# A change to a kernel

A Trainium2 kernel in raw Bass. Each change is traced through the code before it is run; then its result is given, and at the end why.

## The inputs

From the reference program:

~~~python
kernel_name = 'mk_flamingo_gated_d1_seqx_r8_6d6b5d'
~~~

The reference program's inputs, by name, type and shape:

~~~text
x: float32 [4, 256, 256]
ctx_1024: float32 [4, 256, 128]
g_xattn: float32 [1]
g_ffn: float32 [1]
L0_xattn_Wq: float32 [128, 128]
L0_xattn_bq: float32 [128]
L0_xattn_Wk: float32 [128, 128]
L0_xattn_bk: float32 [128]
L0_ffn_rw1: float32 [256, 128]
L0_ffn_rw2: float32 [128, 8]
L0_ffn_w1: float32 [8, 256, 1024]
L0_ffn_b1: float32 [8, 1024]
L0_ffn_w2: float32 [8, 1024, 256]
L0_ffn_b2: float32 [8, 256]
~~~

## The kernel

This version passes the check below. Parts that the changes do not touch are left out, as marked.

~~~python
import concourse.bass as bass
from concourse import mybir
from contextlib import ExitStack
P = 128
B, L, D = 4, 256, 256
C = 128
TOK = B * L
T = TOK // P
N_EXP, HID, TOPK = 8, 1024, 2
DC = D // P
HC = HID // P
RH = 128
EPS = 1e-5
BLOCKS = (TOPK * TOK + N_EXP + N_EXP * (P - 1)) // P
SLOTS = 1 << (BLOCKS * P - 1).bit_length()
ROWS_X = 1 + TOK + N_EXP
ZERO_TOKEN = 1 + TOK
SECOND = 2 * TOK
ROWS_Y = SECOND + TOK + 1
SKIP = 8 * TOK
# ... lines 21 to 25 left out
CAT = 2 * N_EXP + 1
PARTS_A, PARTS_B = (0, 0, 0, 1, 1, 2), (0, 1, 2, 0, 1, 0)
KCAT = len(PARTS_A) * CAT
# ... lines 29 to 35 left out
C_DUM = C_TOK + TOPK * T
# ... lines 37 to 40 left out
def flamingo_moe_kernel(nc, x, ctx_in, g_x, g_f, Wq, bq, Wk, bk, rw1, rw2, w1, b1, w2, b2, consts, out):
    F32, F16, BF16, I32 = mybir.dt.float32, mybir.dt.float16, mybir.dt.bfloat16, mybir.dt.int32
# ... lines 43 to 46 left out
    with ctx:
        def sb(name, shape, dt):
            return ctx.enter_context(nc.sbuf_tensor(name, shape, dt))
        def sem(name):
            return ctx.enter_context(nc.semaphore(name))
        x_table = nc.dram_tensor("x_table", [ROWS_X, 2 * D], F16, kind="Internal").ap()
        y_table = nc.dram_tensor("y_table", [ROWS_Y, D], F32, kind="Internal").ap()
        w_table = nc.dram_tensor("w_table", [ROWS_Y, 1], F32, kind="Internal").ap()
        w_hi = sb("w_hi", [P, QUARTERS, QW], F16)
# ... lines 56 to 63 left out
        w1f_hi = [w1f[:, u, 0, :].bitcast(F16).rearrange("p (d n) -> p d n", d=DC) for u in range(2)]
# ... lines 65 to 71 left out
        cfT = sb("cfT", [P, TOK], F32)
        qT = sb("qT", [P, TOK], F32)
        kT = sb("kT", [P, TOK], F32)
        prob = sb("prob", [P, 2, 2, L], F32)
        probT = sb("probT", [P, 2, 2, L], F32)
        lnT = sb("lnT", [P, 2, 2, L], F32)
        split = [v[:, :].bitcast(F16).rearrange("p (u j n) -> p u j n", u=2, j=2)[:, u]
                 for v in (cfT, probT[:, :, :, :].rearrange("p a b n -> p (a b n)")) for u in range(2)]
# ... lines 80 to 86 stand in the diff
            lnx_flat[:, 2 * D * b:2 * D * b + 2 * D].rearrange("p (c n) -> p c n", c=2) for b in (2, 3)]
        diag = qT[:, :].rearrange("p (b j n) -> p b j n", b=B, j=2)
        cf_flat = cf[:, :, :].rearrange("p t n -> p (t n)")
# ... lines 90 to 96 left out
        cb = sb("cb", [KCAT, D], F32)
# ... lines 98 to 111 left out
        ident16 = sb("ident16", [P, P], F16)
        identb = sb("identb", [P, P], BF16)
        upper16 = sb("upper16", [P, P], F16)
        ones16 = sb("ones16", [P, P], F16)
        iota16 = sb("iota16", [P, P], F16)
        col0 = sb("col0", [P, P], F16)
        te = [P, T, N_EXP]
        TE = T * N_EXP
        wprod = qT[:, 4 * L - 4 * TE:4 * L - 2 * TE].rearrange("p (k t e) -> p k t e", k=TOPK, t=T)
        dcat = qT[:, 4 * L - 2 * TE:4 * L].rearrange("p (k t e) -> p k t e", k=TOPK, t=T)
        elg = sb("elg", te, F32)
        top = sb("top", [P, TOPK, T], F32)
        E16 = sb("E16", [P, TOPK, T, N_EXP], F16)
        M16 = sb("M16", [P, 2 * T - 1, N_EXP], F16)
        tot = sb("tot", [P, TOPK, N_EXP], F32)
# ... lines 127 to 130 left out
        dumb = sb("dumb", [P, N_EXP], F16)
        oh = lnT[:, :, :, :].rearrange("p a b n -> p (a b n)").bitcast(F16)
        REST = BLOCKS - N_EXP
        oh_first = oh[:, 0:TOPK * TE].rearrange("p (k t e) -> p k t e", k=TOPK, t=T)
        oh_rest = lnx_flat[:, 6 * D:7 * D].bitcast(F16)[:, 0:TOPK * T * REST].rearrange("p (k n) -> p k n", n=REST)
        Etok = sb("Etok", [P, TOPK, T, N_EXP], F16)
        ltok = sb("ltok", [P, TOPK, T], F32)
        ohr = prob[:, :, :, :].rearrange("p a b n -> p (a b n)").bitcast(F16).rearrange(
            "p (k n) -> p k n", n=P)
        eb = sb("eb", [P, BLOCKS], I32)
# ... lines 141 to 148 left out
        held_v = sb("held_v", [P, 1], F32)
        warm = sb("warm", [P, 3], F32)
        z = sb("z", [P, T], F32)
        wk = sb("wk", [P, TOPK, T], F32)
        act_f = sb("act_f", [P, TOPK, N_EXP], F32)
        cat = sb("cat", [P, T, CAT], F32)
        catT = kT[:, 0:4 * P].bitcast(BF16)[0:KCAT, :]
        cb_rest, cat_rest = qT[0:KCAT, 0:D], qT[:, 0:T * CAT].rearrange("p (t e) -> p t e", t=T)
        cb_parts = [qT[0:KCAT, D + P * n:D + P * n + P].bitcast(BF16) for n in range(3)]
        cb_wide = qT[0:KCAT, D + 3 * P:D + 5 * P].bitcast(BF16)
        cb_split = cb_wide[:, 0:D]
        cat_split = lnx_flat[:, 4 * D:4 * D + T * KCAT // 2].bitcast(BF16).rearrange("p (t e) -> p t e", t=T)
        zeros = lnx_flat[:, 7 * D:8 * D]
        owner = prob[:, :, :, :].rearrange("p a b n -> p (a b n)").bitcast(F16).rearrange("p (u t n) -> p u t n", u=2, t=T)
# ... lines 163 to 165 left out
        xg = probT[:, :, :, :].rearrange("p a b n -> p (a b n)").bitcast(F16).rearrange(
            "p (u n) -> p u n", u=4)
        xT = cfT[:, 0:2 * D].bitcast(F16).rearrange("p (u n) -> p u n", u=2)
        h_hi = cf[:, :, :].rearrange("p t n -> p (t n)").bitcast(F16).rearrange(
# ... lines 170 to 172 left out
        ysb = lnx_flat[:, 0:4 * D].rearrange("p (u n) -> p u n", u=4)
        yw_hi = [ysb[:, 2 + u, 0:P].bitcast(F16) for u in range(2)]
        yw_lo = [ysb[:, 2 + u, P:D].bitcast(BF16) for u in range(2)]
        bank = [ctx.enter_context(nc.psum_tensor(f"bank{i}", [P, 512], F32)) for i in range(8)]
# ... lines 177 to 181 left out
        pick = scratch[:, at:at + TOPK * T].rearrange("p (k t) -> p k t", k=TOPK)
        slot, r_i = [scratch[:, at + n * TOPK * T:at + (n + 1) * TOPK * T].bitcast(I32) for n in (1, 2)]
        r_f = scratch[:, at + 3 * TOPK * T:at + 4 * TOPK * T]
# ... lines 185 to 191 stand in the diff
        thr = cst[:, C_THR:C_THR + N_EXP]
        eend = cst[:, C_END:C_END + N_EXP]
        iota_b = cst[:, C_BLK:C_BLK + BLOCKS]
        tokp1 = cst[:, C_TOK:C_TOK + TOPK * T].rearrange("p (k t) -> p k t", k=TOPK)
        dcode = cst[:, C_DUM:C_DUM + N_EXP]
        tile_base = cst[:, C_TILE:C_TILE + T]
        in_part = [cst[0:KCAT, C_PART + n:C_PART + n + 1] for n in range(3)]
        in_cst, in_ctx, in_wqk, in_bqk, in_gate = [
            sem(n) for n in ("in_cst", "in_ctx", "in_wqk", "in_bqk", "in_gate")]
        in_x = [sem("in_x0"), sem("in_x1")]
        in_router, in_bias = sem("in_router"), sem("in_bias")
        in_w = [sem(f"in_w{r}") for r in range(RING)]
        hi_ready, lo_pool, lo_dve = sem("hi_ready"), sem("lo_pool"), sem("lo_dve")
        v_step = sem("v_step")
        small_ready, zero_ready, zero_sent = sem("small_ready"), sem("zero_ready"), sem("zero_sent")
        filler_ready = sem("filler_ready")
        var_ready, std_ready = sem("var_ready"), sem("std_ready")
        tg_ready = sem("tg_ready")
        tr_w, tr_ctx = sem("tr_w"), sem("tr_ctx")
        wT_ready, ctxT_a, ctxT_v = sem("wT_ready"), sem("ctxT_a"), sem("ctxT_v")
        q_done, k_done, q_ready, k_ready = sem("q_done"), sem("k_done"), sem("q_ready"), sem("k_ready")
        rinv_ready = sem("rinv_ready")
        energy, max_ready, exp_ready, prob_ready = sem("energy"), sem("max_ready"), sem("exp_ready"), sem("prob_ready")
        tr_ln, tr_p, probT_ready = sem("tr_ln"), sem("tr_p"), sem("probT_ready")
        lnT_v, lnT_a = sem("lnT_v"), sem("lnT_a")
        mixed, x2_ready, xn_ready = sem("mixed"), sem("x2_ready"), sem("xn_ready")
        tr_xn, xnT_ready, xnT_v, rh_done, rh_ready, logits = sem("tr_xn"), sem("xnT_ready"), sem("xnT_v"), sem("rh_done"), sem("rh_ready"), sem("logits")
        high_ready, split_ready = sem("high_ready"), sem("split_ready")
        table_sent = [sem("table_sent0"), sem("table_sent1")]
        choice_ready, counted, onehot_ready, rest_ready, codes_done, index_ready, eb_ready = [
            sem(n) for n in ("choice_ready", "counted", "onehot_ready", "rest_ready", "codes_done", "index_ready",
                             "eb_ready")]
        yidx_ready = sem("yidx_ready")
        elg_ready, hh_ready, hi_pool = sem("elg_ready"), sem("hh_ready"), sem("hi_pool")
        w1_fetched = [sem("w1_fetched0"), sem("w1_fetched1")]
        gcol_ready, ycol_ready = sem("gcol_ready"), sem("ycol_ready")
        gathered = [sem(f"gathered{s}") for s in range(4)]
        used_ready = sem("used_ready")
        scattered = [sem(f"scattered{s}") for s in range(4)]
        tr_x, xT_ready, h_done, gelu_done, h_ready, y_done, y_ready = [
            sem(n) for n in ("tr_x", "xT_ready", "h_done", "gelu_done", "h_ready", "y_done", "y_ready")]
# ... lines 233 to 238 stand in the diff
        first_scaled, first_added, both_added, all_added = [
            sem(n) for n in ("first_scaled", "first_added", "both_added", "all_added")]
        in_y = [[sem(f"in_y{k}_{q}") for q in range(T // 2)] for k in range(TOPK)]
# ... lines 242 to 257 left out
        JN = BLOCKS // 2
        LEAST = (TOPK * TOK + N_EXP + P - 1) // P
        LEAST_LAST, LEAST_ODD = (LEAST - 1) // 2, LEAST // 2
        def count(engine, col, least, most):
            return engine.value_load(used_i[0:1, col:col + 1], min_val=0, max_val=most - least) + least
        def last_pair(engine):
            return count(engine, 0, LEAST_LAST, JN - 1)
        def odd_blocks(engine):
            return count(engine, 1, LEAST_ODD, JN)
        def used_blocks(engine):
            return count(engine, 2, LEAST, BLOCKS)
        OUT_BANK = (2, 3, 6, 7)
        FOUR = 4
        NS = N_EXP
        JS = NS // 2
        def static(i):
            return isinstance(i, int) and i < NS
# ... lines 275 to 294 left out
        def _(sp):
            sp.dma_start(cst[:, :], consts).then_inc(in_cst, 16)
            sp.dma_start(cf[:, :, :], ctx_in.rearrange("b (p j) c -> p b j c", p=P)).then_inc(in_ctx, 16)
            for h in range(2):
                sp.dma_start(xs[:, 4 * h:4 * h + 4, :],
                             x[2 * h:2 * h + 2, :, :].rearrange("b (p j) n -> p b j n", p=P)).then_inc(in_x[h], 16)
            sp.dma_start(b1r, b1.rearrange("e (c p) -> (e c) p", p=P)).then_inc(in_bias, 16)
            sp.dma_start(rw1_s[:, :, :], rw1.rearrange("(d p) n -> p d n", p=P)).then_inc(in_router, 16)
            sp.dma_start(rw2_s[:, :], rw2).then_inc(in_router, 16)
            for q in range(QUARTERS):
                if q >= RING:
                    sp.wait_ge(*high_done(q - RING))
                    sp.wait_ge(*low_done(q - RING))
                if q == 16:
                    sp.wait_ge(gathered[0], 16)
# ... lines 310 to 316 left out
                sp.dma_start(dst, src).then_inc(in_w[q % RING], 16)
            sp.wait_ge(zero_ready, 2)
            for g in range(len(PARTS_B)):
                sp.dma_start(cb[CAT * g + N_EXP:CAT * g + 2 * N_EXP, :], b2).then_inc(in_cb, 16)
            def fetch_w1(j, u):
                e = sp.value_load(eb[0:1, bass.ds(2 * j + u, 1)], min_val=0, max_val=N_EXP - 1)
                if not isinstance(j, int) or j > JS:
                    sp.wait_ge(h_done, 4 * j + 2 * u - 2)
                for h in range(2):
                    sp.dma_start(w1f[:, u, h, :].bitcast(I32).unsqueeze(1),
                                 w1_words[h][:, bass.ds(e, 1), 0:QW]).then_inc(w1_fetched[u], 16)
            sp.wait_ge(eb_ready, 1)
            wait_weights(sp, QUARTERS - 3)
            fetch_w1(JS, 0)
# ... lines 331 to 339 stand in the diff
                sp.dma_start(cb[CAT * g:CAT * g + N_EXP, :],
                             y_table[ZERO_TOKEN:ZERO_TOKEN + N_EXP, :]).then_inc(in_cb, 16)
            with sp.Fori(JS + 3, JN - 1) as j:
                with sp.If(j < jl):
                    for u in range(2):
                        fetch_w1(j, u)
            for u in range(2):
                fetch_w1(jl, u)
            wait_weights(sp, QUARTERS - 1)
# ... lines 349 to 355 stand in the diff
            for q in range(T // 2):
                sp.wait_ge(out_ready, q + 1)
                sp.dma_start(out.rearrange("b (p j) n -> p b j n", p=P)[:, q, :, :],
                             y_in[:, 2 * q:2 * q + 2, :]).then_inc(out_sent, 16)
            sp.wait_ge(out_sent, 16 * (T // 2))
        @block.gpsimd
        def _(pool):
            wait = pool.wait_ge
            def lows(a, b):
                for q in range(a, b):
                    if by_dve(q):
                        continue
                    wait(*high_done(q))
# ... lines 369 to 372 left out
            def own(a, b):
                for q in range(a, b):
                    wait(in_w[q % RING], 16 * (q // RING + 1))
                    nc.gpsimd.tensor_copy(w_hi[:, q, :], stage[:, q % RING, :]).then_inc(hi_pool, 1)
                    lows(q, q + 1)
            def token_low(b):
                wait(high_ready, b + 1)
# ... lines 380 to 384 left out
            def gather(i, u):
# ... lines 386 to 388 left out
                else:
                    nc.gpsimd.tensor_copy(gcol[:, s:s + 1], gidx[:, bass.ds(i, 1)]).then_inc(gcol_ready, 1)
                    wait(gcol_ready, i - NS + 1)
                    hold(NS + 2 + u)
                    rows = gcol[:, s:s + 1]
                nc.gpsimd.indirect_dma_start(
                    out=xg[:, s, :], out_offset=None, in_=x_table,
                    in_offset=bass.IndirectOffsetOnAxis(ap=rows, axis=0)).then_inc(gathered[s], 16)
            def refill(i, u, freed, landed):
                wait(tr_x, freed + 1)
                wait(gathered[xg_slot(i, u)], landed)
                gather(i, u)
            def put(i, u):
# ... lines 402 to 404 left out
                else:
                    nc.gpsimd.tensor_copy(ycol[:, u:u + 1], yidx[:, bass.ds(i, 1)]).then_inc(ycol_ready, 1)
                    wait(ycol_ready, i - NS + 1)
                    rows = ycol[:, u:u + 1]
                wait(y_ready, i + 1)
                hold(i if static(i) else NS + u)
                nc.gpsimd.indirect_dma_start(
                    out=y_table, out_offset=bass.IndirectOffsetOnAxis(ap=rows, axis=0),
# ... lines 413 to 420 left out
            wait(index_ready, 1)
            wait(zero_sent, 32)
            for u in range(2):
                wait(table_sent[u], 32)
# ... lines 425 to 431 left out
            wait(yidx_ready, 1)
# ... lines 433 to 439 left out
            wait(index_ready, 2)
# ... lines 441 to 445 left out
            def pair(j):
                for u in range(2):
                    refill(2 * j + 2 + u, u, 2 * j + u, 16 * (j - 1))
                    put(2 * j - 2 + u, u)
            pool.wait_ge(used_ready, 1)
            jl, odd, used = last_pair(pool), odd_blocks(pool), used_blocks(pool)
            pair(JS)
            nc.gpsimd.memset(zeros, 0.0).then_inc(zeros_ready, 1)
            nc.gpsimd.memset(w_slot[:, :], 0.0).then_inc(zeros_ready, 1)
# ... lines 455 to 471 stand in the diff
                    out=w_slot[:, u:u + 1], out_offset=None, in_=w_table,
                    in_offset=bass.IndirectOffsetOnAxis(ap=last_row[:, u:u + 1], axis=0), bounds_check=ROWS_Y - 1,
                    oob_is_err=False).then_inc(in_w_slot, 16)
            pair(JS + 3)
            for u in range(2):
                nc.gpsimd.indirect_dma_start(
                    out=y_table, out_offset=bass.IndirectOffsetOnAxis(ap=last_row[:, u:u + 1], axis=0),
                    in_=zeros, in_offset=None, bounds_check=ROWS_Y - 1, oob_is_err=False).then_inc(zeros_sent, 16)
            with pool.Fori(JS + 4, JN - 1) as j:
                with pool.If(j < jl):
                    pair(j)
            put(2 * jl - 2, 0)
            with pool.If(2 * jl + 1 < used):
                put(2 * jl - 1, 1)
            for q in range(T // 2):
                wait(first_scaled, q + 1)
# ... lines 488 to 490 left out
        def _(act):
# ... lines 492 to 497 left out
                    act.wait_ge(in_w[q % RING], 16 * (q // RING + 1))
                    nc.scalar.activation(w_hi[:, q, :], stage[:, q % RING, :], ACT.Copy).then_inc(hi_ready, 1)
# ... lines 500 to 505 stand in the diff
                                 bank[2][:, :].rearrange("c (b j p) -> c b j p", b=2, j=2), ACT.Copy).then_inc(ctxT_a, 1)
            def project(h):
# ... lines 508 to 611 left out
            def gelu_half(i, u, e, half):
                act.wait_ge(h_done, 2 * i + half + 1)
                for c in range(4):
                    cc = 4 * half + c
                    bias = b1T[:, e * HC + cc:e * HC + cc + 1] if isinstance(e, int) else b1T[:, bass.ds(e * HC + cc, 1)]
                    h = bank[(0 if u == 0 else 6) + half][:, c * P:c * P + P]
                    last = nc.scalar.activation(h, h, ACT.Gelu, bias=bias)
# ... lines 619 to 625 stand in the diff
                                     ACT.Copy).then_inc(hh_ready, 1)
            at_half = (16, 17, 18, 20, 21, 22, 23, 24, 25, 27, 28, 29, 30, 31, 32, 32, 32)
            for i in range(NS):
                for half in range(2):
                    gelu_half(i, i % 2, i, half)
                    hidden_high(i, i % 2, half)
# ... lines 632 to 651 stand in the diff
                act.wait_ge(scattered[2 + u], 32)
                nc.scalar.activation(yw_hi[u], bank[4 + u][:, 0:D], ACT.Copy, scale=w_slot[:, u:u + 1]).then_inc(high_y[u], 1)
            def scale_first(q):
                act.wait_ge(in_y[0][q], 16)
                for t in (2 * q, 2 * q + 1):
                    last = nc.scalar.activation(y_in[:, t, :], y_in[:, t, :], ACT.Copy, scale=wk[:, 0, t:t + 1])
# ... lines 658 to 676 stand in the diff
            def step(ins):
                steps[0] += 1
                ins.then_inc(v_step, 1)
# ... lines 680 to 686 left out
            nc.vector.memset(zrow, 0.0).then_inc(zero_ready, 1)
# ... lines 688 to 696 left out
            nc.vector.tensor_copy(identb[:, :], ident)
# ... lines 698 to 741 left out
                    last = nc.vector.bn_aggr(mv2[:, t, :], bns2[:, t, :])
                last.then_inc(var_ready, 1)
            def second_norm(b):
# ... lines 745 to 750 stand in the diff
                    nc.vector.scalar_tensor_tensor(out=lnx[:, t, :], in0=xs[:, t, :], scalar=mv2[:, t, 0:1],
                                                   in1=inverse[:, t % 2:t % 2 + 1].broadcast_to([P, D]),
                                                   op0=ALU.subtract, op1=ALU.mult).then_inc(xn_ready, 1)
# ... lines 754 to 793 left out
            dve.wait_ge(logits, B)
            lg = bank[1][:, 0:T * N_EXP].rearrange("p (t e) -> p t e", t=T)
            for k in range(TOPK):
# ... lines 797 to 809 left out
            kte = [P, TOPK, T * N_EXP]
# ... lines 811 to 828 left out
            for k in range(0, TOPK * T, FOUR):
# ... lines 830 to 842 left out
            kb = [P, TOPK * T, REST]
            def scatter_rows(a, b, c, spare):
                nc.vector.tensor_scalar(spare, c, 0.0, float(SKIP), ALU.is_equal, ALU.mult)
                step(nc.vector.tensor_scalar(yt2[:, a:b], c, 0.0, float(SECOND), ALU.is_lt, ALU.mult))
                step(nc.vector.tensor_tensor(out=spare, in0=spare, in1=yt2[:, a:b], op=ALU.add))
                step(nc.vector.tensor_tensor(out=yidx[:, a:b], in0=spare, in1=gidx[:, a:b], op=ALU.add))
            def counts_of_choices():
                nc.vector.tensor_reduce(out=tot[:, :, :],
                                        in_=bank[5][:, 0:P].rearrange("p (k t e) -> p k e t", k=TOPK, t=T),
# ... lines 852 to 866 left out
            def rest_of_blocks(spare):
                starts = spare[:, 0:N_EXP]
                rslot, blk_i = [spare[:, TOPK * T * n:TOPK * T * (n + 1)].bitcast(I32) for n in (1, 2)]
                slotb = spare[:, TE:2 * TE].rearrange("p (t e) -> p t e", t=T)
                rprod = spare[:, 2 * TE:4 * TE].rearrange("p (k t e) -> p k t e", k=TOPK, t=T)
                same = bank[5][:, D:D + TOPK * T * REST].rearrange("p (k n) -> p k n", n=REST)
# ... lines 873 to 889 left out
            def experts_of_blocks(spare):
# ... lines 891 to 899 left out
                nc.vector.tensor_scalar(eb[:, :], found, float(N_EXP - 1), None, ALU.min).then_inc(eb_ready, 1)
            def used_counts(spare):
# ... lines 902 to 904 left out
                used = ((0, P + LEAST_LAST * 2 * P, 2 * P), (1, LEAST_ODD * 2 * P, 2 * P), (2, LEAST * P, P))
                for n, least, size in used:
# ... lines 907 to 910 left out
                for n, least, size in used:
                    last = nc.vector.tensor_scalar(used_i[:, n:n + 1], whole[:, n:n + 1], size.bit_length() - 1, None,
                                                   ALU.logical_shift_right)
                last.then_inc(used_ready, 1)
            def rest_of_indices(spare):
# ... lines 916 to 921 left out
                nc.vector.tensor_copy(held_v[:, :], spare[:, 0:1]).then_inc(index_ready, 1)
            def xT_copy(i, u):
                dve.wait_ge(tr_x, i + 1)
                if not isinstance(i, int) or i > 1:
                    dve.wait_ge(h_done, 2 * i - 2)
                nc.vector.tensor_copy(xT[:, u, :].bitcast(I32),
                                      bank[2 + u][:, 0:D].bitcast(I32)).then_inc(xT_ready, 1)
            def hidden_of(u, half):
                return bank[(0 if u == 0 else 6) + half][:, :].rearrange("p (c n) -> p c n", n=P)
            def hidden_low(i, u, half):
                cs = slice(4 * half, 4 * half + 4)
# ... lines 933 to 944 stand in the diff
                nc.vector.tensor_copy(ysb[:, y_slot(i, u), :], bank[4 + u][:, 0:D]).then_inc(y_ready, 1)
            wp2 = wprod.rearrange("p k t e -> p k (t e)")
            def weights_of_choices():
# ... lines 948 to 951 left out
                                             in1=elg[:, :, :].rearrange("p t e -> p (t e)").unsqueeze(1).broadcast_to(kte),
                                             op=ALU.mult))
                step(nc.vector.tensor_reduce(out=wk[:, :, :], in_=wprod, axis=X, op=ALU.add))
# ... lines 955 to 960 stand in the diff
                step(nc.vector.tensor_tensor(out=dcat[:, k, :, :], in0=e_bc(act_f[:, k, :]), in1=E16[:, k, :, :],
                                             op=ALU.subtract))
                step(nc.vector.tensor_tensor(out=dcat[:, k, :, :], in0=dcat[:, k, :, :], in1=t_bc(wk[:, k, :]),
                                             op=ALU.mult))
                step(nc.vector.tensor_tensor(out=wprod[:, k, :, :], in0=e_bc(act_f[:, k, :]), in1=t_bc(wk[:, k, :]),
                                             op=ALU.mult))
            def constant_sum():
# ... lines 968 to 970 left out
                nc.vector.tensor_tensor(out=cat[:, :, N_EXP:2 * N_EXP], in0=wprod[:, 0, :, :], in1=wprod[:, 1, :, :],
                                        op=ALU.add).then_inc(cat_ready, 1)
            def cat_parts():
                dve.wait_ge(cat_ready, 1)
                part = [cat_split[:, :, CAT * g:CAT * (g + 1)] for g in range(len(PARTS_A))]
# ... lines 976 to 978 left out
                nc.vector.tensor_tensor(out=part[5], in0=cat_rest, in1=part[3], op=ALU.subtract).then_inc(cat_split_ready, 1)
                nc.vector.tensor_copy(part[1], part[0]).then_inc(cat_split_ready, 1)
                nc.vector.tensor_copy(part[2], part[0]).then_inc(cat_split_ready, 1)
                nc.vector.tensor_copy(part[4], part[3]).then_inc(cat_split_ready, 1)
            def constant_parts():
# ... lines 984 to 988 left out
            def constant_choice():
# ... lines 990 to 995 left out
            def owners(u, b):
                step(nc.vector.tensor_copy(last_token[:, u:u + 1], gidx[:, bass.ds(b, 1)]))
                step(nc.vector.tensor_scalar(tile_of[u], tile_base, last_token[:, u:u + 1], 0.5, ALU.add, ALU.mult))
                for t in range(0, T, FOUR):
                    nc.vector.tensor_tensor(out=owner[:, u, t:t + FOUR, :], in0=iota16[:, :].unsqueeze(1).broadcast_to(kf),
                                            in1=tile_of[u][:, t:t + FOUR].unsqueeze(2).broadcast_to(kf),
                                            op=ALU.is_equal).then_inc(owner_ready, 1)
# ... lines 1003 to 1012 left out
            hidden_low(0, 0, 0)
            ahead = {0: (15,), 1: (18,), 2: (19,), 3: (22,), 4: (25,), 5: (26,), 6: (30,)}
            behind = {0: (17,), 2: (21,), 3: (24,), 5: (28, 29), 6: (31,)}
            for i in range(NS - 1):
# ... lines 1017 to 1019 left out
                hidden_low(i, u, 1)
                xT_copy(i + 2, u)
                if i == 1:
                    rest_of_starts(aside[u])
                elif i == 2:
                    rest_of_blocks(aside[u])
                elif i == 3:
                    rest_of_indices(aside[u])
                elif i == 4:
                    experts_of_blocks(aside[u])
                    used_counts(aside[u])
                for q in behind.get(i, ()):
                    low(q)
                hidden_low(i + 1, 1 - u, 0)
# ... lines 1034 to 1060 stand in the diff
            def low_of_y(u):
                dve.wait_ge(high_y[u], 1)
                nc.vector.scalar_tensor_tensor(out=yw_lo[u], in0=bank[4 + u][:, 0:D], scalar=w_slot[:, u:u + 1], in1=yw_hi[u],
                                               op0=ALU.mult, op1=ALU.subtract).then_inc(low_y[u], 1)
            def add_second(q):
                dve.wait_ge(first_added, q + 1)
                dve.wait_ge(in_y[1][q], 16)
                for t in (2 * q, 2 * q + 1):
# ... lines 1069 to 1099 stand in the diff
            e_bank = [1, 2, 0, 7]
            def keep_busy(n, b, data):
                for _ in range(n):
# ... lines 1103 to 1107 left out
            for a in range(2):
                last = tr(bank[0][:, C * a:C * a + C], wqk[:, a, :], ident)
            last.then_inc(tr_w, 1)
            pe.wait_ge(in_ctx, 16)
            for h in range(2):
                for t in range(4):
                    last = tr(bank[1 + h][:, P * t:P * t + P], cf[:, 4 * h + t, :], ident)
# ... lines 1115 to 1130 left out
            def lnT_tr(b):
# ... lines 1132 to 1139 left out
                for c in range(2):
                    for j in range(2):
                        last = tr(o[:, L * c + P * j:L * c + P * j + P], xs[:, 2 * b + j, P * c:P * c + P], ident)
# ... lines 1143 to 1161 left out
            def xnT_tr(b):
                pe.wait_ge(xn_ready, 2 * b + 2)
                for c in range(2):
                    for j in range(2):
                        last = tr(bank[e_bank[b]][:, L * c + P * j:L * c + P * j + P], lnx[:, 2 * b + j, P * c:P * c + P], ident)
# ... lines 1167 to 1219 left out
            tr(bank[7][:, 0:HC * N_EXP], b1r, cst[0:HC * N_EXP, C_ID:C_ID + HC * N_EXP]).then_inc(tr_w, 1)
# ... lines 1221 to 1237 left out
            for kt in range(TOPK * T):
# ... lines 1239 to 1241 left out
                last = mm(bank[0][:, 0:N_EXP], ohr[:, kt, :], oh_first[:, kt // T, kt % T, :], start=False,
                          stop=(kt == TOPK * T - 1))
            last.then_inc(codes_done, 1)
            keep_busy(14, 1, filler)
            def rest_of_codes():
                pe.wait_ge(rest_ready, 1)
                for kt in range(TOPK * T):
                    last = mm(bank[4][:, D:D + REST], ohr[:, kt, :], oh_rest[:, kt, :], start=(kt == 0),
                              stop=(kt == TOPK * T - 1))
                last.then_inc(codes_done, 1)
            def tokens_tr(i, u):
                s = xg_slot(i, u)
                pe.wait_ge(*tokens_in(i, u))
                for c in range(2 * DC):
                    if c < DC:
                        last = tr(bank[2 + u][:, :].bitcast(F16)[:, P * c:P * c + P], xg[:, s, P * c:P * c + P], ident16[:, :])
                    else:
                        last = tr(bank[2 + u][:, :].bitcast(BF16)[:, P * c:P * c + P],
                                  xg[:, s, P * c:P * c + P].bitcast(BF16), identb[:, :])
                last.then_inc(tr_x, 1)
            experts = [pe.alloc_register(f"expert_{n}") for n in ("before", "even")]
            def load_experts(j):
                for k, r in enumerate(experts):
                    pe.load(r, eb[0:1, bass.ds(2 * j - 1 + k, 1)])
            def up(i, u, e, c):
                if c == 0:
                    pe.wait_ge(xT_ready, i + 1)
                    if e is None:
                        pe.wait_ge(w1_fetched[u], 16 * (i - u) - 32 * (JS - 1))
# ... lines 1271 to 1284 left out
            def down(i, u, e, c):
# ... lines 1286 to 1288 left out
                ex = e if isinstance(e, int) else bass.ds(e, 1)
                mm(o, h_hi[:, u, c, :], w2_hi[:, ex, 1, c, :], start=(c == 0), stop=False)
                mm(o, h_hi[:, u, c, :], w2_lo[:, ex, 1, c, :], start=False, stop=False)
                last = mm(o, h_lo[:, u, c, :], w2_hi[:, ex, 1, c, :], start=False, stop=(c == HC - 1))
                if c == HC - 1:
                    last.then_inc(y_done, 1)
# ... lines 1295 to 1301 left out
            for i in range(NS):
                u = i % 2
                wait_weights(pe, QPE * i + 1)
                for half in range(2):
# ... lines 1306 to 1316 left out
                    if i == NS - 1 and half == 0:
                        pe.wait_ge(eb_ready, 1)
                        pe.reg_mov(experts[0], NS - 1)
                        pe.load(experts[1], eb[0:1, 2 * JS:2 * JS + 1])
# ... lines 1321 to 1333 stand in the diff
                eb_ = first_half(j)
                load_experts(j + 1)
                for half in range(2):
                    ups(i + 1, 1, None, half)
                    if half == 0:
                        tokens_tr(i + 2, 0)
                    downs(i, 0, eb_, half)
            wait_weights(pe, QUARTERS - 1)
# ... lines 1342 to 1353 stand in the diff
                mm(bank[OUT_BANK[q]][:, D:2 * D], catT[:, P * t + P:P * t + 2 * P], cb_split, start=False, stop=False)
            def owned_by(u, final):
                pe.wait_ge(high_y[u], 1)
# ... lines 1357 to 1368 left out
            with pe.If(2 * jl + 1 < used):
                for half in range(2):
                    ups(2 * jl + 1, 1, None, half)
                    downs(2 * jl, 0, eb_, half)
                el = pe.value_load(eb[0:1, bass.ds(2 * jl + 1, 1)], min_val=0, max_val=N_EXP - 1)
# ... lines 1374 to 1381 left out
            with pe.Else():
                first_constants()
                for c in range(HC):
                    down(2 * jl, 0, eb_, c)
# ... lines 1386 to 1392 left out
def shape_constants():
    import numpy as np
    c = np.zeros((P, C_ALL), np.float32)
# ... lines 1396 to 1401 left out
    lt = np.zeros((N_EXP, N_EXP + 1), np.float32)
# ... lines 1403 to 1409 left out
    c[:, C_TOK:C_TOK + TOPK * T] = np.concatenate([token, -token], axis=1)
# ... lines 1411 to 1416 left out
def kernel(**inputs):
# ... lines 1418 to 1430 left out
    args.append(nc.dram_tensor("out_0", (B, L, D), _mybir.dt.float32, kind="ExternalOutput").ap())
# ... lines 1432 to 1434 left out
~~~

## The check

Each version is built for the chip and then run in the instruction-level simulator with its race detector on. The run must end, and the outputs must be finite and agree with the reference within bounds. A version can fail by a data race, a semaphore race, a deadlock, NaN or inf, wrong values, a read of memory that it has not written, or a refusal by the build. The simulator fills memory that was never written with NaN and refuses most reads of bytes that still belong to an earlier tile.

## Change 1, to the kernel above

~~~diff
--- before.py
+++ after.py
@@ -80,7 +80,8 @@
         xnT = kT[:, :].rearrange("p (u c n) -> p u c n", u=2, c=2)
         rh = qT[:, 0:3 * L].rearrange("p (u n) -> p u n", u=3)
         lnx_flat = lnx[:, :, :].rearrange("p t n -> p (t n)")
-        zrow = lnx_flat[0:N_EXP, 0:D].bitcast(F16)
+        zrow32 = lnx_flat[0:N_EXP, 0:D]
+        zrow = zrow32.bitcast(F16)
         wqk = lnx_flat[:, 2 * D:2 * D + 2 * C].rearrange("p (a n) -> p a n", a=2)
         wqkT = lnx_flat[:, 3 * D:3 * D + 2 * C].rearrange("p (a n) -> p a n", a=2)
         xT_of = [lnT[:, 0, :, :], lnT[:, 1, :, :]] + [
@@ -185,7 +186,7 @@
         second = scratch[:, 4 * TE:5 * TE].rearrange("p (t e) -> p t e", t=T)
         sprod = scratch[:, 6 * TE:8 * TE].rearrange("p (k t e) -> p k t e", k=TOPK, t=T)
         aside = [bank[2 + u][:, 2 * P:4 * P] for u in range(2)]
-        tile_of = [aside[1 - u][:, 0:T] for u in range(2)]
+        tile_of = [aside[u][:, 0:T] for u in range(2)]
         ident = cst[:, C_ID:C_ID + P]
         desc = cst[:, C_DESC:C_DESC + N_EXP]
         lt = cst[:, C_LT:C_LT + N_EXP * (N_EXP + 1)].rearrange("p (a b) -> p a b", a=N_EXP)
@@ -233,6 +234,7 @@
         tr_cat, catT_ready, cat_ready, cat_split_ready, cb_ready, in_cb, out_ready, out_sent = [
             sem(n) for n in ("tr_cat", "catT_ready", "cat_ready", "cat_split_ready", "cb_ready", "in_cb", "out_ready",
                              "out_sent")]
+        wk_ready = sem("wk_ready")
         weights_sent, row_ready, zeros_ready, zeros_sent, in_w_slot, owner_ready = [
             sem(n) for n in ("weights_sent", "row_ready", "zeros_ready", "zeros_sent", "in_w_slot", "owner_ready")]
         high_y, low_y = [[sem(f"{n}_y{u}") for u in range(2)] for n in ("high", "low")]
@@ -331,9 +333,15 @@
             fetch_w1(JS, 1)
             sp.wait_ge(used_ready, 1)
             jl, odd = last_pair(sp), odd_blocks(sp)
-            for j in (JS + 1, JS + 2):
-                for u in range(2):
-                    fetch_w1(j, u)
+            for u in range(2):
+                fetch_w1(JS + 1, u)
+            sp.wait_ge(wk_ready, 1)
+            for k in range(TOPK):
+                sp.dma_start(w_table[1 + k * SECOND:1 + k * SECOND + TOK, :].rearrange(
+                    "(b p j) o -> p b (j o)", b=B, j=2), wk[:, k, :].rearrange("p (b j) -> p b j", b=B)).then_inc(
+                        weights_sent, 16)
+            for u in range(2):
+                fetch_w1(JS + 2, u)
             for i in range(JS, NS):
                 sp.wait_ge(*scattered_by(i, i % 2))
             for g in range(len(PARTS_B)):
@@ -349,7 +357,7 @@
             sp.wait_ge(zeros_sent, 32)
             sp.wait_ge(scattered[0], 16 * jl - 32)
             sp.wait_ge(scattered[1], 16 * odd - 48)
-            for k, q in ((0, 0), (0, 1), (1, 0), (0, 2), (1, 1), (0, 3), (1, 2), (1, 3)):
+            for k, q in [(k, q) for k in range(TOPK) for q in range(T // 2)]:
                 r0 = 1 + k * SECOND + 2 * q * P
                 sp.dma_start((y_in, y_in2)[k][:, 2 * q:2 * q + 2, :],
                              y_table[r0:r0 + 2 * P, :].rearrange("(p t) n -> p t n", p=P)).then_inc(in_y[k][q], 16)
@@ -455,17 +463,9 @@
             for u, b in ((0, 2 * jl), (1, 2 * odd - 1)):
                 nc.gpsimd.tensor_copy(last_row[:, u:u + 1], yidx[:, bass.ds(b, 1)]).then_inc(row_ready, 1)
             pair(JS + 1)
-            wait(zeros_ready, 2)
-            nc.gpsimd.dma_start(w_table[0:1, :], zeros[0:1, 0:1]).then_inc(weights_sent, 16)
-            nc.gpsimd.dma_start(w_table[1 + TOK:1 + SECOND, :].rearrange("(p j) o -> p (j o)", p=P),
-                                zeros[:, 0:TOK // P]).then_inc(weights_sent, 16)
-            wait(cat_ready, 1)
-            for k in range(TOPK):
-                nc.gpsimd.dma_start(w_table[1 + k * SECOND:1 + k * SECOND + TOK, :].rearrange(
-                    "(b p j) o -> p b (j o)", b=B, j=2), wk[:, k, :].rearrange("p (b j) -> p b j", b=B)).then_inc(
-                        weights_sent, 16)
             pair(JS + 2)
             wait(weights_sent, 64)
+            wait(zeros_ready, 2)
             wait(row_ready, 2)
             for u in range(2):
                 nc.gpsimd.indirect_dma_start(
@@ -500,6 +500,9 @@
             act.wait_ge(zero_ready, 1)
             act.dma_start(x_table[0:1, :], zrow[0:1, :]).then_inc(zero_sent, 16)
             act.dma_start(x_table[ZERO_TOKEN:ROWS_X, :], zrow).then_inc(zero_sent, 16)
+            act.dma_start(w_table[0:1, :], zrow32[0:1, 0:1]).then_inc(weights_sent, 16)
+            act.dma_start(w_table[1 + TOK:1 + SECOND, :].rearrange("(p j) o -> p (j o)", p=N_EXP),
+                          zrow32[:, 0:TOK // N_EXP]).then_inc(weights_sent, 16)
             nc.scalar.activation(warm[:, 0:1], eps[:, :], ACT.Sqrt)
             act.wait_ge(tr_ctx, 2)
             nc.scalar.activation(cfT[:, 512:1024].rearrange("c (b p j) -> c b j p", b=2, j=2),
@@ -619,7 +622,7 @@
                 last.then_inc(gelu_done, 1)
             def hidden_high(i, u, half):
                 act.wait_ge(gelu_done, 2 * i + half + 1)
-                if half == 0 and i > 1:
+                if half == 0 and (not isinstance(i, int) or i > 1):
                     act.wait_ge(y_done, i - 1)
                 nc.scalar.activation(h_hi[:, u, 4 * half:4 * half + 4, :],
                                      bank[(0 if u == 0 else 6) + half][:, :].rearrange("p (c n) -> p c n", n=P),
@@ -632,20 +635,23 @@
                     high(at_half[2 * i + half], at_half[2 * i + half + 1])
             act.wait_ge(used_ready, 1)
             jl, used = last_pair(act), used_blocks(act)
-            def gelus(i, u):
-                e = act.value_load(eb[0:1, bass.ds(i, 1)], min_val=0, max_val=N_EXP - 1)
-                for half in range(2):
-                    gelu_half(i, u, e, half)
-            with act.Fori(JS, JN - 1) as j:
-                with act.If(j < jl):
-                    for u in range(2):
-                        gelus(2 * j + u, u)
-            gelus(2 * jl, 0)
             def catT_copies():
                 act.wait_ge(tr_cat, 1)
                 for h in range(2):
                     nc.scalar.activation(catT[:, 4 * P * h:4 * P * (h + 1)], aside[h].bitcast(BF16)[0:KCAT, :],
                                          ACT.Copy).then_inc(catT_ready, 1)
+            def gelus(i, u, aside_of_half=None):
+                e = act.value_load(eb[0:1, bass.ds(i, 1)], min_val=0, max_val=N_EXP - 1)
+                for half in range(2):
+                    gelu_half(i, u, e, half)
+                    hidden_high(i, u, half)
+                    if half == 0 and aside_of_half:
+                        aside_of_half()
+            with act.Fori(JS, JN - 1) as j:
+                with act.If(j < jl):
+                    for u in range(2):
+                        gelus(2 * j + u, u)
+            gelus(2 * jl, 0, catT_copies)
             def high_of_y(i, u):
                 act.wait_ge(y_done, i + 1)
                 act.wait_ge(in_w_slot, 32)
@@ -658,19 +664,16 @@
                 last.then_inc(first_scaled, 1)
             with act.If(2 * jl + 1 < used):
                 gelus(2 * jl + 1, 1)
-                catT_copies()
                 high_of_y(2 * jl, 0)
                 scale_first(0)
                 high_of_y(2 * jl + 1, 1)
-                scale_first(1)
+                for q in range(1, T // 2):
+                    scale_first(q)
             with act.Else():
-                catT_copies()
                 high_of_y(2 * jl - 1, 1)
-                scale_first(0)
-                scale_first(1)
+                for q in range(T // 2):
+                    scale_first(q)
                 high_of_y(2 * jl, 0)
-            for q in range(2, T // 2):
-                scale_first(q)
         @block.vector
         def _(dve):
             steps = [0]
@@ -745,6 +748,7 @@
                 dve.wait_ge(std_ready, SECOND_DEV[b])
                 if b == 0:
                     dve.wait_ge(zero_sent, 32)
+                    dve.wait_ge(weights_sent, 32)
                 inverse = bank[3 + b][:, 0:2]
                 step(nc.vector.reciprocal(inverse, rstd2[:, 2 * b:2 * b + 2]))
                 for t in (2 * b, 2 * b + 1):
@@ -933,12 +937,6 @@
                 dve.wait_ge(hh_ready, 2 * i + half + 1)
                 nc.vector.tensor_tensor(out=h_lo[:, u, cs, :], in0=hidden_of(u, half), in1=h_hi[:, u, cs, :],
                                         op=ALU.subtract).then_inc(h_ready, 1)
-            def hidden_split(i, u, half):
-                if half == 0:
-                    dve.wait_ge(y_done, i - 1)
-                dve.wait_ge(gelu_done, 2 * i + half + 1)
-                nc.vector.tensor_copy(h_hi[:, u, 4 * half:4 * half + 4, :], hidden_of(u, half)).then_inc(hh_ready, 1)
-                hidden_low(i, u, half)
             def y_copy(i, u):
                 dve.wait_ge(y_done, i + 1)
                 slot_free(dve, i, u)
@@ -955,6 +953,7 @@
                 step(nc.vector.scalar_tensor_tensor(out=wk[:, :, :], in0=wk[:, :, :], scalar=tg[:, 1:2],
                                                     in1=z[:, :].unsqueeze(1).broadcast_to([P, TOPK, T]),
                                                     op0=ALU.mult, op1=ALU.mult))
+                nc.vector.memset(held_v[:, :], 0.0).then_inc(wk_ready, 1)
             def constant_weights(k):
                 if k == 0:
                     step(nc.vector.tensor_scalar(act_f[:, :, :], tot[:, :, :], 0.0, None, ALU.is_gt))
@@ -1034,27 +1033,32 @@
                 y_copy(i, u)
             def pair(j, between=(), behind=()):
                 i = 2 * j
-                if isinstance(j, int) and j == JS:
-                    hidden_low(i - 1, 1, 1)
-                else:
-                    hidden_split(i - 1, 1, 1)
+                hidden_low(i - 1, 1, 1)
                 xT_copy(i + 1, 1)
-                hidden_split(i, 0, 0)
+                hidden_low(i, 0, 0)
                 y_copy(i - 1, 1)
                 for work in between:
                     work()
-                hidden_split(i, 0, 1)
+                hidden_low(i, 0, 1)
                 xT_copy(i + 2, 0)
-                hidden_split(i + 1, 1, 0)
+                hidden_low(i + 1, 1, 0)
                 y_copy(i, 0)
                 for work in behind:
                     work()
-            pair(JS, behind=(weights_of_choices,))
-            dve.wait_ge(used_ready, 1)
-            jl, odd, used = last_pair(dve), odd_blocks(dve), used_blocks(dve)
-            pair(JS + 1, (lambda: constant_weights(0), lambda: constant_weights(1)), (constant_sum, cat_parts))
-            pair(JS + 2, (lambda: owners(0, 2 * jl),), (lambda: owners(1, 2 * odd - 1),))
-            pair(JS + 3, (constant_parts,), (constant_choice,))
+            loaded = {}
+            def load_last_pair():
+                dve.wait_ge(used_ready, 1)
+                loaded["last_pair"] = last_pair(dve)
+            def load_odd_blocks():
+                loaded["odd_blocks"] = odd_blocks(dve)
+            def load_used_blocks():
+                loaded["used_blocks"] = used_blocks(dve)
+            pair(JS, (weights_of_choices,), (load_last_pair,))
+            pair(JS + 1, (lambda: constant_weights(0), lambda: constant_weights(1)), (constant_sum, load_odd_blocks))
+            jl, odd = loaded["last_pair"], loaded["odd_blocks"]
+            pair(JS + 2, (cat_parts,), (lambda: owners(0, 2 * jl), load_used_blocks))
+            used = loaded["used_blocks"]
+            pair(JS + 3, (lambda: owners(1, 2 * odd - 1),), (constant_parts, constant_choice))
             with dve.Fori(JS + 4, JN - 1) as j:
                 with dve.If(j < jl):
                     pair(j)
@@ -1069,31 +1073,34 @@
                     last = nc.vector.scalar_tensor_tensor(out=y_in[:, t, :], in0=y_in2[:, t, :], scalar=wk[:, 1, t:t + 1],
                                                           in1=y_in[:, t, :], op0=ALU.mult, op1=ALU.add)
                 last.then_inc(both_added, 1)
-            hidden_split(2 * jl - 1, 1, 1)
+            hidden_low(2 * jl - 1, 1, 1)
             xT_copy(2 * jl + 1, 1)
-            hidden_split(2 * jl, 0, 0)
-            with dve.If(2 * jl + 1 < used):
-                y_copy(2 * jl - 1, 1)
-                hidden_split(2 * jl, 0, 1)
-                hidden_split(2 * jl + 1, 1, 0)
-                low_of_y(0)
-                hidden_split(2 * jl + 1, 1, 1)
-                add_second(0)
-                low_of_y(1)
-                add_second(1)
-            with dve.Else():
-                hidden_split(2 * jl, 0, 1)
-                low_of_y(1)
-                add_second(0)
-                add_second(1)
-                low_of_y(0)
-            for q in range(2, T // 2):
-                add_second(q)
-            for q in range(T // 2):
+            hidden_low(2 * jl, 0, 0)
+            def add_last(q):
                 dve.wait_ge(both_added, q + 1)
                 dve.wait_ge(all_added, q + 1)
                 nc.vector.tensor_tensor(out=y_in[:, 2 * q:2 * q + 2, :], in0=bank[OUT_BANK[q]][:, :].rearrange(
                     "p (t n) -> p t n", t=2), in1=y_in[:, 2 * q:2 * q + 2, :], op=ALU.add).then_inc(out_ready, 1)
+            with dve.If(2 * jl + 1 < used):
+                y_copy(2 * jl - 1, 1)
+                hidden_low(2 * jl, 0, 1)
+                hidden_low(2 * jl + 1, 1, 0)
+                low_of_y(0)
+                hidden_low(2 * jl + 1, 1, 1)
+                low_of_y(1)
+                add_second(0)
+                add_second(1)
+            with dve.Else():
+                hidden_low(2 * jl, 0, 1)
+                low_of_y(1)
+                add_second(0)
+                low_of_y(0)
+                add_second(1)
+            add_second(2)
+            add_last(0)
+            add_second(3)
+            for q in range(1, T // 2):
+                add_last(q)
         @block.tensor
         def _(pe):
             mm, tr = nc.tensor.matmul, nc.tensor.transpose
@@ -1321,13 +1328,15 @@
                         pe.wait_ge(used_ready, 1)
                         jl = last_pair(pe)
                         used = used_blocks(pe)
-            def first_half(j):
+            def first_half(j, between=None):
                 ea, eb_ = [pe.snap(r, min_val=0, max_val=N_EXP - 1) for r in experts]
                 for half in range(2):
                     ups(2 * j, 0, None, half)
                     if half == 0:
                         tokens_tr(2 * j + 1, 1)
                     downs(2 * j - 1, 1, ea, half)
+                    if half == 0 and between:
+                        between()
                 return eb_
             def pair(j):
                 i = 2 * j
@@ -1342,12 +1351,14 @@
             with pe.Fori(JS, JN - 1) as j:
                 with pe.If(j < jl):
                     pair(j)
-            eb_ = first_half(jl)
-            pe.wait_ge(cat_split_ready, 4)
-            pe.wait_ge(xT_ready, 2 * jl + 2)
-            for t in range(T):
-                last = tr(aside[t // 4].bitcast(BF16)[0:KCAT, P * (t % 4):P * (t % 4) + P], cat_split[:, t, :], identb[:, :])
-            last.then_inc(tr_cat, 1)
+            def cat_tr():
+                pe.wait_ge(cat_split_ready, 4)
+                pe.wait_ge(xT_ready, 2 * jl + 2)
+                for t in range(T):
+                    last = tr(aside[t // 4].bitcast(BF16)[0:KCAT, P * (t % 4):P * (t % 4) + P], cat_split[:, t, :],
+                              identb[:, :])
+                last.then_inc(tr_cat, 1)
+            eb_ = first_half(jl, cat_tr)
             def constants_of(q):
                 t = 2 * q
                 mm(bank[OUT_BANK[q]][:, :], catT[:, P * t:P * t + P], cb_wide, start=True, stop=False)
~~~

### Trace

1. Hunks in order.
 - `zrow32` names the fp32 view of `lnx_flat[0:8, 0:256]`; `zrow` becomes its F16 bitcast.
 - `tile_of[u]` moves from `aside[1 - u]` to `aside[u]` (bank 2+u, fp32 columns 256 to 263).
 - New semaphore `wk_ready`.
 - SP: two `wk` to `w_table` DMAs go between `fetch_w1(JS + 1, ...)` and `fetch_w1(JS + 2, ...)`; the `in_y` load order changes.
 - Pool: four `w_table` DMAs and `wait(cat_ready, 1)` go; `wait(zeros_ready, 2)` moves later.
 - ACT: two zero DMAs to `w_table`; `hidden_high` inside `gelus`; `catT_copies` inside `gelus(2 * jl, 0, ...)`; `scale_first` reordered.
 - DVE: wait on `weights_sent` 32 in `second_norm`; `hidden_split` removed; memset of `held_v` for `wk_ready`; the side work of the pairs reordered; register loads spread out; tail reordered.
 - PE: `cat_tr` moves into the first half of `first_half(jl, ...)`.

2. Zero DMAs. `TOK`=1024 and `SECOND`=2048, so `w_table[1025:2049]` is 1024 rows, giving 8 partitions of 128. `zrow32[:, 0:128]` is 8 by 128, fp32 to fp32, with no cast. Are the bytes written first? ACT waits `zero_ready` 1, which `nc.vector.memset(zrow, 0.0).then_inc(zero_ready, 1)` raises, and 512 F16 zeros cover the 256 fp32 words. Can `lnx` overwrite them early? The printed first overwrite of `lnx[:, 0, :]` is in `second_norm(0)`, which now has `dve.wait_ge(weights_sent, 32)`. Both DMAs are needed to reach 32, so partial counts do not pass.

3. Can the SP increments fill that 32? SP issues them after `sp.wait_ge(wk_ready, 1)`, and `wk_ready` is raised in pair(JS), after DVE has left `second_norm`. So no. Pool's 64 needs all four DMAs, and it waits 64. The row ranges are 0, 1 to 1024, 1025 to 2048 and 2049 to 3072: disjoint and within `ROWS_Y`=3073.

4. `wk` data. The last write to `wk` is inside `step(...)`, followed by `nc.vector.memset(held_v[:, :], 0.0).then_inc(wk_ready, 1)`. The rest of `step` is left out; the Trainium skill's vector page says that a same-engine read-after-write needs a wait, and the step chains in `weights_of_choices` (`wk` written, then read) need `step` to supply one. The memset then starts after `wk` has landed. `held_v` is one fp32 per partition, written earlier by `rest_of_indices` at i=3 on the same queue, with waited work between. In the printed lines nobody writes `wk` later.

5. SP cycle check. `fetch_w1(5, 0)` and `(5, 1)` wait `h_done` 18 and 20, meaning up(8) and up(9). `wk_ready` needs `y_copy(7,1)`, thus down(7), which precedes. `fetch_w1(6, ...)` waits 22 and 24, up(10) and up(11); those need fetches 4 and 5 only. up(12) asks `w1_fetched[0]` for 16*12-96=96, which is fetches 4, 5, 6. Pool reaches its wait on 64 after pair(6), which wants `tr_x` 13 and 14; transposes 12 and 13 follow up(11) and up(12), and SP has issued fetch 6 independently of pool's wait. No cycle.

6. Pool. The first printed uses of `zeros` and `w_slot` after the removed DMAs are the gather and scatter below `wait(zeros_ready, 2)`. Both memsets are therefore finished. `wait(cat_ready, 1)` went with the `wk` reads it guarded, which now have `wk_ready`.

7. Does `tile_of` meet a PE write in the same bank? In DVE pair(j) with i=2j, `between` follows `xT_copy(i+1,1)`. PE may then run up(i+1) and `tokens_tr(i+2,0)` into bank 2, while bank 3 is next written by `tokens_tr(i+3,1)` after up(i+2), which waits `xT_copy(i+2,0)`, later on DVE. So `between` may use only bank 3, and `behind` only bank 2.
 - `owners(0, 2 * jl)` is now `behind` in pair 6 and uses bank 2: `xT_copy(14,0)` has finished with the transpose, and the next write, transpose 16, waits for `xT_copy(15,1)` in pair 7.
 - `owners(1, ...)` is `between` in pair 7 and uses bank 3: the next write, transpose 17, waits for `xT_copy(16,0)`.
 The swapped index matches the swapped places.

8. Other moved DVE work. `weights_of_choices` uses `wprod`, `elg`, `wk`, all SBUF in the printed lines. `cat_parts` still follows `constant_sum` (`cat_ready`) and precedes `constant_parts`, so `cat_rest` in `qT[:, 0:136]` is done before `cb_rest` reuses `qT[:, 0:256]`; `cb_wide` at 640 to 895 overlaps `wprod` only after it was summed. `constant_parts` lines are left out. `odd` is loaded in pair 5 and used from pair 6; `used` is loaded in pair 6 and used after the loop. `used_ready` is waited in pair 4.

9. `hidden_high` on ACT. For dynamic i the wait is `y_done` i-1, i.e. down(i-2), the previous reader of `h_hi[:, u]`. At i=8: 7 counts, down(6) done. PE issues down(i-2) entirely before up(i) half 0, so ACT's wait cannot block up(i). `hh_ready` then has one producer, and DVE's wait 2i+half+1 follows its order: i=8, half 0 gives 17 after the 16 static ones. `h_lo` is written after `hh_ready`, hence after down(i-2). ACT's read and DVE's read of the hidden bank are serialized by `hh_ready`.

10. `cat_tr`. PE order at jl: up(2jl) half 0, `tokens_tr(2jl+1)`, down(2jl-1) half 0, `cat_tr`. It waits `xT_ready` 2jl+2. DVE gets there after `hidden_low(2jl-1,1,1)`, whose `hh_ready` comes from ACT before `gelus(2jl)`; that copy also asks `h_done` 4jl, already reached by up(2jl-1). Thus it opens. Both token copies have then left banks 2 and 3. ACT reads the `aside` halves after `tr_cat`; PE continues into up half 1 and the down bank, not banks 2 or 3. The first constants' wait is left out; its producers still make two `catT_ready` increments. ACT's `tr_cat` wait stands after `hidden_high` half 0, so nothing PE needs before `cat_tr` sits behind it. `cat_split_ready` 4 is met in pair 6, and jl is at least 8 (`LEAST`=17), so pair 6 always ran.

11. Tail, odd case with an extra block. DVE `low_of_y(0)` precedes `hidden_low(2jl+1,1,1)`. ACT gives `high_y[0]` after `gelus(2jl+1)`; this needs up(2jl+1) half 1, not that hidden_low, and down(2jl), whose `h_ready` came earlier. It closes. In the Else case ACT scales all four before `high_of_y(2jl,0)`; `in_y` depends on puts up to 2jl-2 and the zero scatter, not on the last y.

12. `add_last(0)` follows both `low_of_y` calls and `add_second(2)`, so PE's `all_added` has all its printed inputs; `add_second(3)` needs only pool's `first_added` 4, which follows ACT's scales. Each `in_y[k][q]` has its own semaphore, so the new load order changes no count. `both_added` and `out_ready` still rise in q order. Memory behind `y_in` and `y_in2` is left out, but the SP waits ahead of the loads are unchanged.

13. Forecast: no fault follows from the printed lines. The riskiest new access is `tile_of` in banks 2 and 3, closed by the move of `owners(0)` to `behind` and `owners(1)` to `between`; next is the early `cat_tr`, closed by `pe.wait_ge(xT_ready, 2 * jl + 2)`. The residue is in the unseen bodies of `constant_parts` and `weights_of_choices`.

Verdict before the run: it passes the check (chance of passing: 83 in 100).

### Result

The version passed the check. It also gave the right result on a Trainium2 chip.

## Why change 1 passed

A near version failed with a data race:

~~~text
PsumBankConflict: PSUM bank conflict (core 0): DVE WRITE(bank3) and the earlier PE WRITE(bank3) both use PSUM bank 3, partitions 0-31, and nothing orders them: the earlier instruction is PE instruction #1274 and engine DVE is only synchronized with PE instructions through #1246.
Prior Instruction I-3404 :  PE Matmult out=[dt.bfloat16@bank3_set+384:[[1024, 128], [1, 128]]] in=[dt.bfloat16@identb_set:[[128, 128], [1, 128]], dt.bfloat16@probT_set+896:[[2048, 128], [1, 128]]] start_tensor_calc=True stop_tensor_calc=True is_transpose=True tile_size=(128, 128) tile_position=(0, 0)  update:S[tr_x]++1
[cut]
~~~

From that version to this one:

~~~diff
--- before.py
+++ after.py
@@ -187,5 +187,5 @@
         sprod = scratch[:, 6 * TE:8 * TE].rearrange("p (k t e) -> p k t e", k=TOPK, t=T)
         aside = [bank[2 + u][:, 2 * P:4 * P] for u in range(2)]
-        tile_of = [aside[1 - u][:, 0:T] for u in range(2)]
+        tile_of = [aside[u][:, 0:T] for u in range(2)]
         ident = cst[:, C_ID:C_ID + P]
         desc = cst[:, C_DESC:C_DESC + N_EXP]
~~~

The place most easily broken is the PSUM bank of `tile_of`. In `pair(j)` with i=2j, the `between` work follows `xT_copy(i + 1, 1)`, which lets PE run `tokens_tr(i + 2, 0)` into bank 2. Bank 3 stays free until `xT_copy(i + 2, 0)`. The `behind` work follows that copy, so PE may run `tokens_tr(i + 3, 1)` into bank 3, while bank 2 waits for the next pair.

The change puts `owners(0, 2 * jl)` in `behind` of pair 6 and `owners(1, 2 * odd - 1)` in `between` of pair 7. With `tile_of = [aside[u][:, 0:T] ...]` they write banks 2 and 3, each then held back from PE.

The near version keeps `aside[1 - u]`, so `owners(0)` writes bank 3 in `behind`. The message shows a DVE write of bank 3 against a PE transpose into bank 3 with `update:S[tr_x]`. The message cuts the DVE instruction, but the two versions differ in the `tile_of` line alone, and of the two `owners` calls only `owners(0)` writes bank 3 in the near version. The transpose is block 15's: block 13's was waited for by `xT_copy(13, 1)`, and block 17's cannot start before `xT_copy(16, 0)`. Columns do not separate them: the transposes fill the first half of the bank, `tile_of` the second. The deciding rule, in the message and the Trainium skill's PSUM page, is by bank and 32-partition quadrant.

The earlier kernel had `1 - u` safely because `owners(0)` stood in `between` and `owners(1)` in `behind`.

The trace in hindsight. The forecast was right, and no step that carries it is found false. Two details are wrong. Step 8 has `odd` used from pair 6, while the printed lines use it first in pair 7, in `owners(1, 2 * odd - 1)`. Step 12 says that `add_second(3)` needs only `first_added` 4, while it also waits for `in_y[1][3]`, a load that SP issues without waiting for `add_last(0)`.

Step 7 decided it: it derived bank 3 for `between` and bank 2 for `behind`, then matched both `owners` calls to the swapped index. Its numbers recount: block 16 waits for `xT_copy(15, 1)`, block 17 for `xT_copy(16, 0)`. Step 5's 16*12-96=96 and step 10's `h_done` 4jl also hold.

Step 4 inferred the waiting inside `step`, whose remaining lines are left out. Steps 8, 10 and 12 set aside unseen bodies (`constant_parts`, the first constants' wait, the memory behind `y_in`). The pass settles these doubts for the simulated run, and the chip gave the right result.

To carry over. When work that uses spare columns of a PSUM bank moves to another place in a pipelined loop, work out which bank the other engine may write from that place on, and check that the index mapping moved with it, since disjoint columns do not separate engines.
